# A change to a kernel

A Trainium2 kernel in raw Bass. Each change is traced through the code before it is run; then its result is given, and at the end why.

## The inputs

From the reference program:

~~~python
kernel_name = 'mk_flamingo_gated_d1_seqx_r2_c312c7'
~~~

The reference program's inputs, by name, type and shape:

~~~text
x: float32 [16, 224, 512]
ctx_1024: float32 [16, 750, 512]
g_xattn: float32 [1]
g_ffn: float32 [1]
L0_xattn_Wq: float32 [512, 512]
L0_xattn_Wk: float32 [512, 512]
L0_xattn_Wv: float32 [512, 512]
L0_xattn_Wo: float32 [512, 512]
L0_ffn_w1: float32 [8, 512, 2048]
L0_ffn_b1: float32 [8, 2048]
L0_ffn_w2: float32 [8, 2048, 512]
L0_ffn_b2: float32 [8, 512]
~~~

## The kernel

This version passes the check below. Parts that the changes do not touch are left out, as marked.

~~~python
from contextlib import ExitStack
import concourse.bass as bass
from concourse import mybir
F32 = mybir.dt.float32
F32R = mybir.dt.float32r
I32 = mybir.dt.int32
ALU = mybir.AluOpType
ACT = mybir.ActivationFunctionType
P = 128
HI, LO = 0, 1
TERMS = ((HI, HI), (HI, LO), (LO, HI))
RSQRT_SEED = float(0x5F3759DF)
EPS = 1e-5
def rsqrt_steps(nc, y, v, tmp, var):
    yield lambda: nc.vector.tensor_scalar(v, var, EPS, None, ALU.add)
    yield lambda: nc.vector.tensor_scalar(y.bitcast(I32), v.bitcast(I32), -0.5, RSQRT_SEED, ALU.mult, ALU.add)
    for _ in range(3):
        yield lambda: nc.vector.scalar_tensor_tensor(out=tmp, in0=y, scalar=-0.5, in1=y, op0=ALU.mult, op1=ALU.mult)
        yield lambda: nc.vector.tensor_tensor(tmp, tmp, v, ALU.mult)
        yield lambda: nc.vector.scalar_tensor_tensor(out=y, in0=tmp, scalar=1.5, in1=y, op0=ALU.add, op1=ALU.mult)
LN_STEPS = 2 + 2 + 11
def flamingo_block(nc, io, scr, out):
    B, L, D = io["x"].shape
    KT = D // P
    S = 3 * io["ctxT"].shape[3] // KT
    HEADS = 4
    HD = P // HEADS
    LT = L // 2
    SC = S // 3
    ST = S // 6
    STEPS = KT * 3
    SCALE = float(HD) ** -0.5
    E, C, _, _ = io["w1"].shape
    FC = 2 * P
    T = B * L // E
    NB = T // L
    COPIES = 3
    assert L == 2 * LT and S == 6 * ST and LT <= P and ST <= P and 2 * L <= 512
    assert T == NB * L and NB == 2 and KT == 4 and T <= 512 and C % 2 == 0 and C >= 4 and E >= 3
    assert B >= 8 and B % 4 == 0 and STEPS == 12
    FILL = [(0, "K", 0), (0, "V", 4), (1, "K", 1), (1, "O", 0), (1, "Q", 2), (2, "K", 2), (2, "O", 1), (2, "V", 5),
            (3, "K", 3), (4, "K", 4), (4, "Q", 3), (5, "K", 5), (5, "T", 0), (5, "T", 1), (6, "K", 6), (6, "U", 0),
            (6, "U", 1), (7, "K", 7), (7, "Q", 0), (7, "S", 0), (7, "V", 0), (8, "K", 8), (8, "V", 1), (9, "K", 9),
            (10, "K", 10), (10, "Q", 1), (10, "V", 2), (11, "K", 11), (11, "V", 3)]
    OWN = [("K", i) for i in range(8)] + [("V", 4), ("V", 5), ("Q", 2)]
    FILL_FIRST = [(0, "K", 8), (1, "K", 11), (2, "T", 0), (2, "T", 1), (3, "Q", 0), (4, "Q", 1), (5, "V", 0), (6, "V", 1),
                  (7, "K", 9), (8, "K", 10)]
    FILL_0 = [f for f in FILL if f[1] in "KQTV" and f[1:] not in (("V", 4), ("V", 5))]
    FILL_0 += [(0, "V", 6), (1, "V", 7), (2, "V", 4), (2, "V", 5)]
    FILL_LAST = [f for f in FILL if f[1] == "O" or f[1:] in OWN]
    FILL_LAST += [(2, "Q", 3), (4, "U", 0), (5, "U", 1), (9, "S", 0)]
    FILL_0.sort(key=lambda f: f[0])
    FILL_LAST.sort(key=lambda f: f[0])
    K_FIRST = {8: 1, 11: 2, 9: 3, 10: 4}
    BANK = {(k, i): g % 3 for g, (_, k, i) in enumerate(FILL)}
    BANK_FIRST = {(k, i): g % 3 for g, (_, k, i) in enumerate(FILL_FIRST)}
    BANK_0 = {(k, i): g % 3 for g, (_, k, i) in enumerate(FILL_0)}
    BANK_BESIDE = {(k, i): g % 3 for g, (_, k, i) in enumerate(FILL_LAST)} | {("K", 6): 0, ("K", 7): 2, ("S", 0): 2}
    BANK_LAST = {("O", 0): 0, ("O", 1): 1, ("U", 0): 2, ("U", 1): 3, ("S", 0): 0}
    W_HI = {2: (4,), 3: (5,), 7: (6,), 8: (7,)}
    W_LO = {1: (2,), 2: (3, 4), 3: (5,), 7: (6,), 8: (7,)}
    CTX_HI = {5: 2}
    CTX_LO = {4: 1, 5: 2}
    CTX_SPLITS = {6: 0, 7: 1, 8: 2}
    HIDDEN_AT = {8: (0, 0), 10: (0, 1), 11: (1, 0)}
    def known(b, value):
        return isinstance(b, int) and b == value
    def fills(b):
        if known(b, -1):
            return FILL_FIRST
        if known(b, 0):
            return FILL_0
        if known(b, B - 1):
            return FILL_LAST
        if known(b, B):
            return [f for f in FILL if f[1] in "OU"] + [(11, "S", 0)]
        return FILL
    def fills_at(b, s):
        return [(k, i) for t, k, i in fills(b) if t == s]
    def bank_of(b, kind, i):
        if known(b, 0):
            return BANK_0[kind, i]
        if known(b, B - 1):
            return BANK_BESIDE[kind, i]
        return (BANK_FIRST if known(b, -1) else BANK)[kind, i]
    def target(b, kind, i):
        return {"K": b + (i + 4) // STEPS, "V": b + (i < 4), "Q": b + (i < 2), "T": b + 1}.get(kind, b - 1)
    def nth(kind, b, i):
        if kind == "K":
            return K_FIRST[i] if known(b, -1) else STEPS * b + 4 + i + 1
        return {"V": 6, "Q": KT, "T": 2, "O": 2, "U": 2, "S": 1}[kind] * target(b, kind, i) + (tile_of(i) if kind == "V" else i) + 1
    def tile_of(i):
        return i - 4 if i >= 6 else i
    def attends(b):
        return not isinstance(b, int) or 0 <= b < B
    def follows(b):
        return not isinstance(b, int) or b > 0
    def prepares(b, ahead=1):
        return not isinstance(b, int) or b + ahead < B
    def own(eng):
        eng.nop(nofuse=True)
    def at(eng, sem_, value):
        if not isinstance(value, int) or value > 0:
            eng.wait_ge(sem_, value)
    def alone(eng, sem_, value):
        at(eng, sem_, value)
        own(eng)
    def batches(eng, body):
        body(-1, -1, 1)
        body(0, 0, 0)
        body(1, 0, 1)
        with eng.Fori(0, (B - 4) // 4) as g:
            for h in (1, 2):
                body(4 * g + 2 * h, 2 * g + h, 0)
                body(4 * g + 2 * h + 1, 2 * g + h, 1)
        body(B - 2, (B - 2) // 2, 0)
        body(B - 1, (B - 2) // 2, 1)
        body(B, B // 2, 0)
    def experts(eng, body):
        body(0)
        body(1)
        with eng.Fori(2, E - 1) as e:
            body(e)
        body(E - 1)
    with ExitStack() as ctx:
        def sb(name, shape, dt=F32):
            return ctx.enter_context(nc.sbuf_tensor(name, shape, dt))
        def sem(name):
            return ctx.enter_context(nc.semaphore(name))
        scores_ps = ctx.enter_context(nc.psum_tensor("scores_ps", [P, HEADS, 512], F32))
        heads_ps = ctx.enter_context(nc.psum_tensor("heads_ps", [P, 512], F32))
        fill_ps = ctx.enter_context(nc.psum_tensor("fill_ps", [P, 3, 512], F32))
# ... lines 133 to 139 left out
        v_sb = sb("v_sb", [P, 2, 6, D])
        probs = sb("probs", [P, 3, HEADS, 2 * L])
        x_ln = sb("x_ln", [P, 2, D])
        x_pair = sb("x_pair", [P, 2, 2, D])
        x_res, x1 = x_pair[0:LT, 0], x_pair[0:LT, 1]
        xnT = sb("xnT", [P, 2, KT, L], F32R)
        oT = sb("oT", [P, 2, KT, L], F32R)
        x1T = sb("x1T", [P, KT, L])
        ident = sb("ident", [P, P])
        g_in = sb("g_in", [P, 2])
        gate = sb("gate", [P, 2])
        stats = sb("stats", [LT, 2, 2, 6])
        mv = sb("mv", [LT, 2, 2, 2])
        st_row = sb("st_row", [4, LT])
        nv = sb("nv", [LT, 2, 2])
        ntmp = sb("ntmp", [LT, 2, 2])
        b1 = sb("b1_sb", [P, 2 * C])
        b2 = sb("b2_sb", [P, KT])
        gb2 = sb("gb2", [P, KT])
        HALF = (KT // 2) * D
        probs_flat = probs[:].rearrange("p a h l -> p (a h l)")
        v_flat = [v_sb[:, n].rearrange("p t d -> p (t d)") for n in range(2)]
# ... lines 162 to 164 left out
        IN_PROBS = 5
# ... lines 166 to 176 left out
        hid_hl = ctx_hl[:].rearrange("p c a t s -> p (c a t s)")[:, 0:8 * T].rearrange("p (s a k l) -> p s a k l", s=2, a=2, k=2)
        norm = xnT[:].rearrange("p a t l -> p (a t l)")[:, 0:2 * T].rearrange("p (a l) -> p a l", a=2).bitcast(F32)
        outT = probs_flat[:, 0:KT * T].rearrange("p (t l) -> p t l", t=KT)
        resT = x_pair[:].rearrange("p a t d -> p (a t d)")[:, 0:KT * T].rearrange("p (t l) -> p t l", t=KT)
        y_ps = scores_ps
        hid_ps = [fill_ps[:, 0, :], fill_ps[:, 1, :], fill_ps[:, 2, :], heads_ps[:]]
        def fill_bank(b, kind, i):
            return scores_ps[:, BANK_LAST[kind, i], :] if known(b, B) else fill_ps[:, bank_of(b, kind, i), :]
        def ctx_chunk(c, a):
            return ctx_hl[:, c, a].rearrange("p t s -> p (t s)")
# ... lines 187 to 190 left out
        s_x_in, s_xr_in, s_g_in, s_gate = sem("x_in"), sem("xr_in"), sem("g_in_s"), sem("gate_s")
        s_ident = sem("ident_s")
        s_xn = sem("xn_ready")
        s_x1 = sem("x1_ready")
        s_ln = [sem("ln_x_step"), sem("ln_x1_step")]
        full = {k: sem(f"full_{k}") for k in "TKVQOUS"}
        hi = {k: sem(f"hi_{k}") for k in "TKQ"}
        done = {k: sem(f"done_{k}") for k in "TKVQUS"}
# ... lines 199 to 203 left out
        s_scores, s_probs, s_av = sem("scores_full"), sem("probs_ready"), sem("av_done")
        s_o_hi, s_o_lo = sem("oT_hi"), sem("oT_lo")
        s_stat_st, s_x1T_st = sem("stat_stored"), sem("x1T_stored")
# ... lines 207 to 216 left out
        def chunk_place(par, c):
            return (3 * par + c) % 2
        def chunk_round(h, par, c):
            return 3 * h + (3 * par + c) // 2
        @block.sync
        def _(sp):
            def load_ctx(n, h, par, c):
                alone(sp, s_ctx_lo, 3 * n + c - 1)
                place = chunk_place(par, c)
                sp.dma_start(ctx_raw[:, place], io["ctxT"][bass.ds(n, 1), c].rearrange("a p s -> p (a s)")
                             ).then_inc(s_ctx_in[place], 16)
            def load_x(dst, b, s):
                sp.dma_start(dst, io["x"][bass.ds(b, 1)].rearrange("a (t p) d -> p (a t) d", p=LT)).then_inc(s, 16)
            def gather_k(b, i):
                r = i % 4
                alone(sp, s_k_st[r], 16 * (3 * b + 2 + i // 4))
                alone(sp, s_scores, STEPS * b + i + 1)
                for t, half in enumerate((HI, LO, HI)):
                    sp.dma_start(k_st3[t * HD:(t + 1) * HD, r].bitcast(F32),
                                 scr["k"][r, half].rearrange("(j p) s -> p j s", p=HD)).then_inc(s_k_in[r], 16)
            def gather_q(b, i):
                n, r = target(b, "Q", i), i % 2
                alone(sp, s_q_st[r], 16 * (2 * n + i // 2 + 1))
                alone(sp, s_scores, STEPS * n + 3 * (i - 2) + 3)
                for t, half in enumerate((HI, HI, LO)):
                    sp.dma_start(q_st3[t * HD:(t + 1) * HD, r].bitcast(F32),
                                 scr["q"][r, half].rearrange("(j p) l -> p j l", p=HD)).then_inc(s_q_in[r], 16)
            def load_w(n):
                sp.dma_start(w_raw[n], io[f"W{'KQVO'[n // 2]}T"][n % 2]).then_inc(s_w_in[n], 16)
            def body(b, h, par):
                nh, npar = (h, 1) if par == 0 else (h + 1, 0)
                for s in range(STEPS):
# ... lines 249 to 254 left out
                    if not known(b, -1) and prepares(b) and s in (1, 2, 7):
                        load_ctx(b + 1, nh, npar, {1: 0, 2: 1, 7: 2}[s])
                    if s == 8 and attends(b):
                        alone(sp, s_x1, 2 * b)
                        load_x(x_res, b, s_xr_in)
                    if s == 9 and prepares(b, 2):
                        alone(sp, full["T"], nth("T", b, 1))
                        load_x(x_ln[0:LT], b + 2, s_x_in)
                    for kind, i in fills_at(b, s):
                        if kind == "K":
                            gather_k(b, i)
                    for kind, i in fills_at(b, s):
# ... lines 267 to 282 left out
            def load_norm(e):
                if known(e, 0):
                    alone(sp, full["Q"], KT * B)
                    alone(sp, s_stat_st, 16 * NB)
                if known(e, 1):
                    alone(sp, s_stat_st, 16 * B)
                alone(sp, s_normed, 2 * e)
                for m in range(2):
                    for i in range(NB):
                        sp.dma_start(norm[:, m, i * L:(i + 1) * L],
                                     scr["stat"][m, bass.ds((e * NB + i) * L, L)].partition_broadcast(P)
                                     ).then_inc(s_norm_in, 16)
            def load_w1(e, c):
                alone(sp, s_ew_lo[1], C * e + c - 1)
                sp.dma_start(w1_raw_flat[c % 2], io["w1"][bass.ds(e, 1), c].rearrange("a p f -> p (a f)")
                             ).then_inc(s_ew_in[1, c % 2], 16)
            def load_w2(e, c):
                alone(sp, s_ew_lo[2], C * e + c - 1)
                if known(e, 0) and c == 1:
                    for r in range(4):
                        alone(sp, s_k_in[r], 16 * COPIES * (STEPS // 4) * B)
                sp.dma_start(w2_raw_flat[c % 2], io["w2"][bass.ds(e, 1), c].rearrange("a p d -> p (a d)")
                             ).then_inc(s_ew_in[2, c % 2], 16)
            def load_b1(e):
                alone(sp, s_gelu, 2 * C * e)
                sp.dma_start(b1[:], io["b1"][bass.ds(e, 1)].rearrange("a p f -> p (a f)")).then_inc(s_b1_in, 16)
            def expert_start():
                alone(sp, s_av, STEPS * (B - 1))
                load_w2(0, 0)
                load_w1(0, 0)
                load_w1(0, 1)
                load_xt(0)
                load_b1(0)
            def expert(e):
                for c in range(C):
# ... lines 318 to 329 left out
                    if c == 5:
                        if known(e, 0):
                            alone(sp, s_x1T_st, 16 * B)
                            alone(sp, full["S"], B)
                        alone(sp, s_out, KT * e)
                        for i in range(NB):
                            sp.dma_start(resT[:, :, i * L:(i + 1) * L],
# ... lines 337 to 359 left out
        def _(pool):
# ... lines 361 to 364 left out
            def store_q(b, i):
                n, r = target(b, "Q", i), i % 2
                alone(pool, done["Q"], nth("Q", b, i))
                alone(pool, s_q_in[r], 16 * COPIES * (2 * n + i // 2))
                pool.dma_start(scr["q"][r].rearrange("h p l -> p h l"), q_stage[:, r].bitcast(F32)
                               ).then_inc(s_q_st[r], 16)
            def store_k(b, i):
                r = i % 4
                alone(pool, done["K"], nth("K", b, i))
                alone(pool, s_k_in[r], 16 * COPIES * (3 * b + 1 + i // 4))
                pool.dma_start(scr["k"][r].rearrange("h p s -> p h s"), k_stage[:, r].bitcast(F32)
                               ).then_inc(s_k_st[r], 16)
            def body(b, h, par):
                for _, kind, i in fills(b):
# ... lines 379 to 384 left out
                        pool.dma_start(scr["x1T"][bass.ds(b - 1, 1)].rearrange("a p t l -> p (a t) l"), x1T[:]
                                       ).then_inc(s_x1T_st, 16)
                    if kind == "S":
                        alone(pool, done["S"], b)
                        pool.dma_start(scr["stat"][:, bass.ds((b - 1) * L, L)].rearrange("m (t p) -> m t p", p=LT), st_row[:]
                                       ).then_inc(s_stat_st, 16)
            batches(pool, body)
            with pool.Fori(0, E - 1) as e:
                alone(pool, s_out, KT * e + KT)
                pool.dma_start(out[bass.ds(e, 1)].rearrange("a p t l -> p (a t) l"), outT).then_inc(s_stored, 16)
            pool.wait_ge(s_stat_st, 16 * B)
            pool.wait_ge(s_x1T_st, 16 * B)
            for r in range(4):
                pool.wait_ge(s_k_st[r], 16 * 3 * B)
            for r in range(2):
                pool.wait_ge(s_q_st[r], 16 * 2 * B)
            pool.wait_ge(s_stored, 16 * (E - 1))
        @block.tensor
        def _(pe):
            def three_terms(out_, lhsT, rhs, halves=None):
                for kt in range(KT):
                    if halves is not None and kt % (KT // 2) == 0:
                        pe.wait_ge(s_w_lo, halves + 2 * kt // KT + 1)
                    for t, (a, c) in enumerate(TERMS):
                        last = pe.matmul(out_, lhsT(kt, a), rhs(kt, c), start=(kt == 0 and t == 0),
                                         stop=(kt == KT - 1 and t == 2))
                return last
# ... lines 412 to 451 left out
            def fill(b, kind, i):
# ... lines 453 to 476 left out
                    last = three_terms(ps[0:ST, :], lambda kt, a: ctx_hl[:, c, a, kt, r * ST:(r + 1) * ST],
                                       lambda kt, a: w["V"][:, a, kt, :], **first)
                elif kind == "Q":
                    if i == 0:
                        pe.wait_ge(done["T"], nth("T", b, 1))
                    first = {}
                    if known(b, -1) and i == 0:
                        first = {"halves": 2}
# ... lines 485 to 491 left out
                    last = three_terms(ps[0:LT, :], lambda kt, a: oT[:, a, kt, i * LT:(i + 1) * LT],
                                       lambda kt, a: w["O"][:, a, kt, :])
                elif kind == "S":
                    pe.wait_ge(s_ln[1], LN_STEPS * b)
                    last = pe.transpose(ps[0:4, 0:LT], mv[:, 1].rearrange("p m t -> p (m t)"), ident[0:LT, 0:LT])
                else:
                    pe.wait_ge(s_x1, 2 * (b - 1) + i + 1)
                    for kt in range(KT):
                        last = pe.transpose(ps[:, kt * LT:(kt + 1) * LT], x1[:, i, kt * P:(kt + 1) * P], ident[0:LT, 0:LT])
                last.then_inc(full[kind], 1)
            def body(b, h, par):
                for s in range(STEPS):
# ... lines 504 to 536 left out
            def y(e, c):
# ... lines 538 to 540 left out
                if c == 0:
                    at(pe, s_out, KT * e)
                    if known(e, 0):
                        pe.wait_ge(s_x1, 2 * B)
                        pe.wait_ge(done["U"], 2 * B)
                        pe.wait_ge(done["S"], B)
                for dt in range(KT):
                    for k in range(2):
                        for t, (a, d) in enumerate(TERMS):
# ... lines 550 to 553 left out
            def expert(e):
                for c in range(C + 1):
                    for k in range(2):
                        if c < C and not (known(e, 0) and c < 3):
                            hidden(e, c, k)
                    if c > 0:
                        y(e, c - 1)
# ... lines 561 to 564 left out
        def _(act):
            def ctx_hi(n, h, par, c):
                act.wait_ge(s_ctx_in[chunk_place(par, c)], 16 * (chunk_round(h, par, c) + 1))
                at(act, full["K"], STEPS * (n - 1) + 9 + c + 1)
                at(act, full["V"], 6 * (n - 1) + 2 * (c + 1))
                nc.scalar.copy(ctx_chunk(c, HI), ctx_raw[:, chunk_place(par, c)]).then_inc(s_ctx_hi, 1)
            def w_hi(n):
                act.wait_ge(s_w_in[n], 16)
                nc.scalar.copy(w["KQVO"[n // 2]][:, HI, (n % 2) * KT // 2:(n % 2 + 1) * KT // 2, :],
                               w_raw_3d[n]).then_inc(s_w_hi, 1)
            def sigmoid(b, s):
                act.wait_ge(s_scores, STEPS * b + s + 1)
                at(act, s_av, STEPS * b + s - 2)
                if known(b, 0) and s == 0:
                    act.wait_ge(s_w_lo, IN_PROBS)
                nc.scalar.activation(probs[0:ST, s % 3], scores_ps[0:ST, :, 0:2 * L], ACT.Sigmoid,
                                     scale=SCALE).then_inc(s_probs, 1)
            def o_hi(b, mt):
                act.wait_ge(s_av, STEPS * b + 3 * mt + 3)
                if mt == 0:
                    at(act, full["O"], 2 * b)
                nc.scalar.copy(oT[:, HI, mt, :], heads_ps[:, 0:L]).then_inc(s_o_hi, 1)
            def leave(b, kind, i):
                if kind == "O":
                    return
                act.wait_ge(full[kind], nth(kind, b, i))
                ps = fill_bank(b, kind, i)
                n = target(b, kind, i)
                if kind == "T":
                    if i == 0:
                        at(act, full["Q"], KT * n)
                    nc.scalar.copy(xnT[:, HI, :, i * LT:(i + 1) * LT],
                                   ps[:, 0:KT * LT].rearrange("p (t l) -> p t l", l=LT)).then_inc(hi["T"], 1)
                elif kind == "K":
                    r = i % 4
                    at(act, s_k_in[r], 16 * COPIES * (3 * b + 1 + i // 4))
                    nc.scalar.copy(k_stage[:, r, HI, :], ps[:, 0:SC]).then_inc(hi["K"], 1)
                elif kind == "Q":
                    at(act, s_q_in[i % 2], 16 * COPIES * (2 * n + i // 2))
                    nc.scalar.copy(q_stage[:, i % 2, HI, :], ps[:, 0:L]).then_inc(hi["Q"], 1)
                elif kind == "S":
                    at(act, s_stat_st, 16 * (b - 1))
                    nc.scalar.copy(st_row[:], ps[0:4, 0:LT]).then_inc(done["S"], 1)
                elif kind == "V":
                    raise AssertionError("values leave by leave_v")
                else:
# ... lines 611 to 614 left out
            def leave_v(b, par, i):
                n, place = target(b, "V", i), par if i >= 4 else 1 - par
                act.wait_ge(full["V"], nth("V", b, i))
                at(act, s_av, STEPS * (n - 1))
                if known(n, 1) and i == 0:
                    act.wait_ge(s_w_lo, 2 * len(w))
                nc.scalar.copy(v_sb[0:ST, place, tile_of(i), :], fill_bank(b, "V", i)[0:ST, :]).then_inc(done["V"], 1)
            def body(b, h, par):
                nh, npar = (h, 1) if par == 0 else (h + 1, 0)
                for s in range(STEPS):
# ... lines 625 to 642 left out
                            nc.scalar.activation(gate[:], g_in[:], ACT.Tanh).then_inc(s_gate, 1)
                    elif s in CTX_SPLITS and prepares(b):
                        ctx_hi(b + 1, nh, npar, CTX_SPLITS[s])
                    if known(b, B - 1):
                        if s == 3:
                            e_hi(0, 1, 0)
                        if s == 6:
# ... lines 650 to 662 left out
            def xt_hi(e):
                at(act, s_hid_full, 2 * C * e)
                if known(e, 0):
                    act.wait_ge(full["Q"], 4 * B)
                for half in range(2):
                    act.wait_ge(s_normed, 2 * e + half + 1)
                    nc.scalar.copy(xt[:, HI, 2 * half:2 * half + 2, :], xt_raw[half]).then_inc(s_xt_hi, 1)
            def e_hi(e, m, c):
                slot = c % 2
                act.wait_ge(s_ew_in[m, slot], 16 * (C // 2 * e + c // 2 + 1))
                if known(e, 0) and c == 0:
                    act.wait_ge(full["V"] if m == 1 else full["K"], (6 if m == 1 else 12) * B)
                if m == 1:
                    at(act, s_hid_full, 2 * (C * e + c - 1))
                    nc.scalar.copy(w1[:, slot, HI], w1_raw[slot]).then_inc(s_ew_hi[1], 1)
                else:
                    at(act, s_y, KT * (C * e + c - 1))
                    nc.scalar.copy(w2[:, slot, HI], w2_raw[slot]).then_inc(s_ew_hi[2], 1)
            def gelu(e, c):
                if c == 0:
                    act.wait_ge(s_b1_in, 16 * (e + 1))
                    if known(e, 0):
                        act.wait_ge(full["T"], 2 * B)
                at(act, s_h_lo, C * e + c)
                for k in range(2):
                    act.wait_ge(s_hid_full, 2 * (C * e + c) + k + 1)
                    nc.scalar.activation(hid[:, k, :], hid_ps[2 * (c % 2) + k][:, 0:T], ACT.Gelu_apprx_tanh,
                                         bias=b1[:, 2 * c + k:2 * c + k + 1]).then_inc(s_gelu, 1)
# ... lines 691 to 707 left out
        def _(dve):
            def ctx_lo(n, par, c):
                dve.wait_ge(s_ctx_hi, 3 * n + c + 1)
                nc.vector.tensor_tensor(ctx_chunk(c, LO), ctx_raw[:, chunk_place(par, c)], ctx_chunk(c, HI).bitcast(F32),
                                        ALU.subtract).then_inc(s_ctx_lo, 1)
            def w_lo(n):
                dve.wait_ge(s_w_hi, n + 1)
                part = w["KQVO"[n // 2]][:, :, (n % 2) * KT // 2:(n % 2 + 1) * KT // 2, :]
                nc.vector.tensor_tensor(part[:, LO], w_raw_3d[n], part[:, HI].bitcast(F32),
                                        ALU.subtract).then_inc(s_w_lo, 1)
            def layernorm(which, n, src, dst, ready, parts=(0, 1, 2)):
                steps = [lambda t=t: nc.vector.bn_stats(stats[:, which, t, :], src[:, t, :]) for t in range(2)]
                steps += [lambda t=t: nc.vector.bn_aggr(mv[:, which, :, t], stats[:, which, t, :]) for t in range(2)]
                steps += list(rsqrt_steps(nc, mv[:, which, 1, :], nv[:, which, :], ntmp[:, which, :], mv[:, which, 1, :]))
                for i, step in enumerate(steps):
                    if (0 if i < 4 else 1) not in parts:
                        continue
                    if i in (2, 3):
                        own(dve)
                    step().then_inc(s_ln[which], 1)
                    dve.wait_ge(s_ln[which], LN_STEPS * n + i + 1)
                for t in range(2 if 2 in parts else 0):
                    last = nc.vector.tensor_scalar(dst[:, t, :], src[:, t, :], mv[:, which, 0, t:t + 1],
                                                   mv[:, which, 1, t:t + 1], ALU.subtract, ALU.mult)
                if 2 in parts:
                    last.then_inc(ready, 1)
            def ln_x(n, *parts):
                if 0 in parts:
                    dve.wait_ge(s_x_in, 16 * (n + 1))
                layernorm(0, n, x_ln[0:LT], x_ln[0:LT], s_xn, parts)
            def ln_x1(b, *parts):
                if 0 in parts:
                    dve.wait_ge(s_x1, 2 * b)
                    at(dve, full["S"], b - 1)
                layernorm(1, b - 1, x1, None, None, parts)
            def o_lo(b, mt):
                dve.wait_ge(s_o_hi, KT * b + mt + 1)
                nc.vector.tensor_tensor(oT[:, LO, mt, :], heads_ps[:, 0:L], oT[:, HI, mt, :].bitcast(F32),
                                        ALU.subtract).then_inc(s_o_lo, 1)
            def leave(b, kind, i):
                ps = fill_bank(b, kind, i)
# ... lines 749 to 770 left out
            def body(b, h, par):
                nh, npar = (h, 1) if par == 0 else (h + 1, 0)
                for s in range(STEPS):
# ... lines 774 to 783 left out
                            ctx_lo(0, 0, CTX_LO[s])
                    elif s in CTX_SPLITS and prepares(b):
                        ctx_lo(b + 1, npar, CTX_SPLITS[s])
                    ln_at = (7, 8) if known(b, B - 1) else (3, 4)
                    if follows(b) and s in ln_at:
                        ln_x1(b, ln_at.index(s))
                    if known(b, 0) and s == 2:
                        ln_x(1, 0, 1, 2)
                    if attends(b) and follows(b) and prepares(b) and s == 0:
                        ln_x(b + 1, 1, 2)
                    if attends(b) and prepares(b, 2) and s == 11:
                        ln_x(b + 2, 0)
                    if known(b, B - 1):
                        if s == 3:
                            e_lo(0, 1, 0)
# ... lines 799 to 813 left out
            def xt_lo(e):
                for half in range(2):
                    dve.wait_ge(s_xt_hi, 2 * e + half + 1)
                    nc.vector.tensor_tensor(xt[:, LO, 2 * half:2 * half + 2, :], xt_raw[half],
                                            xt[:, HI, 2 * half:2 * half + 2, :].bitcast(F32), ALU.subtract
                                            ).then_inc(s_xt_lo, 1)
            def e_lo(e, m, c):
                slot = c % 2
                wm, raw = (w1, w1_raw) if m == 1 else (w2, w2_raw)
                dve.wait_ge(s_ew_hi[m], C * e + c + 1)
                nc.vector.tensor_tensor(wm[:, slot, LO], raw[slot], wm[:, slot, HI].bitcast(F32), ALU.subtract
                                        ).then_inc(s_ew_lo[m], 1)
# ... lines 826 to 836 left out
            def normalise(e):
                dve.wait_ge(s_xt_in, 16 * 2 * NB * (e + 1))
                dve.wait_ge(s_norm_in, 32 * NB * (e + 1))
                bc = [norm[:, m, :].unsqueeze(1).broadcast_to([P, KT // 2, T]) for m in range(2)]
                for half in range(2):
                    nc.vector.tensor_tensor(xt_raw[half], xt_raw[half], bc[0], ALU.subtract).then_inc(s_centred, 1)
                for half in range(2):
                    dve.wait_ge(s_centred, 2 * e + half + 1)
                    nc.vector.tensor_tensor(xt_raw[half], xt_raw[half], bc[1], ALU.mult).then_inc(s_normed, 1)
            def add_bias(e):
                dve.wait_ge(s_b2_in, 16 * (e + 1))
                nc.vector.tensor_scalar(gb2[:], b2[:], gate[:, 1:2], None, ALU.mult).then_inc(s_gb2, 1)
                dve.wait_ge(s_gb2, e + 1)
                dve.wait_ge(s_res_in, 16 * NB * (e + 1))
                for dt in range(KT):
                    nc.vector.tensor_scalar(resT[:, dt, :], resT[:, dt, :], gb2[:, dt:dt + 1], None, ALU.add
                                            ).then_inc(s_res, 1)
            def leave_y(e):
                at(dve, s_stored, 16 * e)
                if known(e, 0):
                    dve.wait_ge(s_av, STEPS * B)
                for dt in range(KT):
                    dve.wait_ge(s_y, KT * (C * (e + 1) - 1) + dt + 1)
                    dve.wait_ge(s_res, KT * e + dt + 1)
                    nc.vector.scalar_tensor_tensor(out=outT[:, dt, :], in0=y_ps[:, dt, 0:T], scalar=gate[:, 1:2],
                                                   in1=resT[:, dt, :], op0=ALU.mult, op1=ALU.add).then_inc(s_out, 1)
# ... lines 863 to 877 left out
            ctx_lo(0, 0, 0)
            w_lo(0)
            w_lo(1)
            ln_x(0, 0, 1, 2)
            batches(dve, body)
            experts(dve, expert)
            leave_y(E - 1)
def build(nc, io, out):
    B, L, D = io["x"].shape
    S = 3 * io["ctxT"].shape[3] * 128 // D
    scr = {
        "k": nc.dram_tensor("k_scr", (4, 2, 128, S // 3), F32).ap(),
        "q": nc.dram_tensor("q_scr", (2, 2, 128, L), F32).ap(),
        "x1T": nc.dram_tensor("x1T_scr", (B, 128, D // 128, L), F32).ap(),
        "stat": nc.dram_tensor("stat_scr", (2, B * L), F32).ap(),
    }
    flamingo_block(nc, io, scr, out)
def kernel(x, ctx_1024, g_xattn, g_ffn, L0_xattn_Wq, L0_xattn_Wk, L0_xattn_Wv, L0_xattn_Wo, L0_ffn_w1, L0_ffn_b1,
           L0_ffn_w2, L0_ffn_b2):
    import numpy as np
    import concourse.bacc as bacc
    from concourse import mybir as mb
    from concourse.bass_utils import run_bass_kernel_spmd
    E, F = L0_ffn_b1.shape
    D = L0_ffn_b2.shape[1]
    B, S, _ = ctx_1024.shape
    def halves(wt):
        return np.asarray(wt).T.reshape(2, 2, 128, D).transpose(0, 2, 1, 3).reshape(2, 128, 2 * D)
    laid = {
        "x": x,
        "ctxT": np.asarray(ctx_1024).reshape(B, 3, S // 3, 4, 128).transpose(0, 1, 4, 3, 2).reshape(B, 3, 128, 4 * S // 3),
        "g_xattn": g_xattn,
        "g_ffn": g_ffn,
        "WQT": halves(L0_xattn_Wq),
        "WKT": halves(L0_xattn_Wk),
        "WVT": halves(L0_xattn_Wv),
        "WOT": halves(L0_xattn_Wo),
        "w1": np.asarray(L0_ffn_w1).reshape(E, 4, 128, F // 256, 256).transpose(0, 3, 2, 1, 4).reshape(E, F // 256, 128, 1024),
        "b1": np.asarray(L0_ffn_b1).reshape(E, F // 128, 128).transpose(0, 2, 1),
        "w2": np.asarray(L0_ffn_w2).reshape(E, F // 256, 2, 128, D).transpose(0, 1, 3, 2, 4).reshape(E, F // 256, 128, 2 * D),
        "b2": np.asarray(L0_ffn_b2).reshape(E, D // 128, 128).transpose(0, 2, 1),
    }
    nc = bacc.Bacc("TRN2", target_bir_lowering=False, num_devices=1)
    arrays, io = {}, {}
    for name, a in laid.items():
        a = np.ascontiguousarray(np.asarray(a))
        arrays[f"{name}_in"] = a
        io[name] = nc.dram_tensor(f"{name}_in", a.shape, mb.dt.from_np(a.dtype), kind="ExternalInput").ap()
    out = nc.dram_tensor("out", (E, 128, D // 128, x.shape[0] * x.shape[1] // E), mb.dt.from_np(np.asarray(x).dtype), kind="ExternalOutput").ap()
    build(nc, io, out)
    r = run_bass_kernel_spmd(nc, [arrays], core_ids=[0])
    y = np.asarray(r.results[0]["out"]).reshape(E, 128, D // 128, B // E, x.shape[1])
    return np.ascontiguousarray(y.transpose(0, 3, 4, 2, 1)).reshape(x.shape)
~~~

## The check

Each version is built for the chip and then run in the instruction-level simulator with its race detector on. The run must end, and the outputs must be finite and agree with the reference within bounds. A version can fail by a data race, a semaphore race, a deadlock, NaN or inf, wrong values, a read of memory that it has not written, or a refusal by the build. The simulator fills memory that was never written with NaN and refuses most reads of bytes that still belong to an earlier tile. The race detector takes semaphore waits and drains, with what follows from them, as order. Queue order serves between TensorE's matmuls and transposes, except in the row-tile case below; on another engine it does not order a compute instruction's write after an earlier compute instruction's read, whatever the distance. It also counts as data races, when nothing orders them, two engines on one PSUM bank and 32-partition quadrant, reads included; two matmuls from different row tiles of one tiling mode into one bank and quadrant; and two Pool instructions in which different Q7 cores both read or both write the same 16 partitions, the cores being counted from each operand's start partition. A wait on an engine's compute instruction covers its earlier compute instructions. Most reads of SBUF or PSUM bytes last written under another tensor's name are refused, padding included.

## Change 1, to the kernel above

~~~diff
--- before.py
+++ after.py
@@ -18,7 +18,7 @@
         yield lambda: nc.vector.scalar_tensor_tensor(out=tmp, in0=y, scalar=-0.5, in1=y, op0=ALU.mult, op1=ALU.mult)
         yield lambda: nc.vector.tensor_tensor(tmp, tmp, v, ALU.mult)
         yield lambda: nc.vector.scalar_tensor_tensor(out=y, in0=tmp, scalar=1.5, in1=y, op0=ALU.add, op1=ALU.mult)
-LN_STEPS = 2 + 2 + 11
+RSQRT_STEPS = 11
 def flamingo_block(nc, io, scr, out):
     B, L, D = io["x"].shape
     KT = D // P
@@ -39,14 +39,14 @@
     assert T == NB * L and NB == 2 and KT == 4 and T <= 512 and C % 2 == 0 and C >= 4 and E >= 3
     assert B >= 8 and B % 4 == 0 and STEPS == 12
     FILL = [(0, "K", 0), (0, "V", 4), (1, "K", 1), (1, "O", 0), (1, "Q", 2), (2, "K", 2), (2, "O", 1), (2, "V", 5),
-            (3, "K", 3), (4, "K", 4), (4, "Q", 3), (5, "K", 5), (5, "T", 0), (5, "T", 1), (6, "K", 6), (6, "U", 0),
-            (6, "U", 1), (7, "K", 7), (7, "Q", 0), (7, "S", 0), (7, "V", 0), (8, "K", 8), (8, "V", 1), (9, "K", 9),
+            (3, "K", 3), (4, "K", 4), (4, "Q", 3), (5, "K", 5), (6, "K", 6), (6, "U", 0),
+            (6, "U", 1), (7, "K", 7), (7, "Q", 0), (7, "V", 0), (7, "S", 0), (8, "K", 8), (8, "V", 1), (9, "K", 9),
             (10, "K", 10), (10, "Q", 1), (10, "V", 2), (11, "K", 11), (11, "V", 3)]
     OWN = [("K", i) for i in range(8)] + [("V", 4), ("V", 5), ("Q", 2)]
     FILL_FIRST = [(0, "K", 8), (1, "K", 11), (2, "T", 0), (2, "T", 1), (3, "Q", 0), (4, "Q", 1), (5, "V", 0), (6, "V", 1),
                   (7, "K", 9), (8, "K", 10)]
-    FILL_0 = [f for f in FILL if f[1] in "KQTV" and f[1:] not in (("V", 4), ("V", 5))]
-    FILL_0 += [(0, "V", 6), (1, "V", 7), (2, "V", 4), (2, "V", 5)]
+    FILL_0 = [f for f in FILL if f[1] in "KQVS" and f[1:] not in (("V", 4), ("V", 5))]
+    FILL_0 += [(0, "V", 6), (1, "V", 7), (1, "S", 1), (2, "V", 4), (2, "V", 5)]
     FILL_LAST = [f for f in FILL if f[1] == "O" or f[1:] in OWN]
     FILL_LAST += [(2, "Q", 3), (4, "U", 0), (5, "U", 1), (9, "S", 0)]
     FILL_0.sort(key=lambda f: f[0])
@@ -88,7 +88,9 @@
     def nth(kind, b, i):
         if kind == "K":
             return K_FIRST[i] if known(b, -1) else STEPS * b + 4 + i + 1
-        return {"V": 6, "Q": KT, "T": 2, "O": 2, "U": 2, "S": 1}[kind] * target(b, kind, i) + (tile_of(i) if kind == "V" else i) + 1
+        if kind == "S":
+            return 1 if i == 1 else b + 2
+        return {"V": 6, "Q": KT, "T": 2, "O": 2, "U": 2}[kind] * target(b, kind, i) + (tile_of(i) if kind == "V" else i) + 1
     def tile_of(i):
         return i - 4 if i >= 6 else i
     def attends(b):
@@ -140,8 +142,10 @@
         v_sb = sb("v_sb", [P, 2, 6, D])
         probs = sb("probs", [P, 3, HEADS, 2 * L])
         x_ln = sb("x_ln", [P, 2, D])
-        x_pair = sb("x_pair", [P, 2, 2, D])
-        x_res, x1 = x_pair[0:LT, 0], x_pair[0:LT, 1]
+        x_t = sb("x_t", [P, KT, L])
+        x_mr = sb("x_mr", [P, 2, L])
+        x_res = sb("x_res", [LT, 2, D])
+        x1 = x_res
         xnT = sb("xnT", [P, 2, KT, L], F32R)
         oT = sb("oT", [P, 2, KT, L], F32R)
         x1T = sb("x1T", [P, KT, L])
@@ -150,7 +154,7 @@
         gate = sb("gate", [P, 2])
         stats = sb("stats", [LT, 2, 2, 6])
         mv = sb("mv", [LT, 2, 2, 2])
-        st_row = sb("st_row", [4, LT])
+        st_row = sb("st_row", [8, LT])
         nv = sb("nv", [LT, 2, 2])
         ntmp = sb("ntmp", [LT, 2, 2])
         b1 = sb("b1_sb", [P, 2 * C])
@@ -177,7 +181,7 @@
         hid_hl = ctx_hl[:].rearrange("p c a t s -> p (c a t s)")[:, 0:8 * T].rearrange("p (s a k l) -> p s a k l", s=2, a=2, k=2)
         norm = xnT[:].rearrange("p a t l -> p (a t l)")[:, 0:2 * T].rearrange("p (a l) -> p a l", a=2).bitcast(F32)
         outT = probs_flat[:, 0:KT * T].rearrange("p (t l) -> p t l", t=KT)
-        resT = x_pair[:].rearrange("p a t d -> p (a t d)")[:, 0:KT * T].rearrange("p (t l) -> p t l", t=KT)
+        resT = v_flat[1][:, 0:KT * T].rearrange("p (t l) -> p t l", t=KT)
         y_ps = scores_ps
         hid_ps = [fill_ps[:, 0, :], fill_ps[:, 1, :], fill_ps[:, 2, :], heads_ps[:]]
         def fill_bank(b, kind, i):
@@ -192,7 +196,10 @@
         s_ident = sem("ident_s")
         s_xn = sem("xn_ready")
         s_x1 = sem("x1_ready")
-        s_ln = [sem("ln_x_step"), sem("ln_x1_step")]
+        s_bn, s_aggr = [sem("bn_x"), sem("bn_x1")], [sem("aggr_x"), sem("aggr_x1")]
+        s_rsqrt, s_mv0 = sem("rsqrt_step"), sem("mv_cleared")
+        s_xT_in, s_mr_in, s_x_cent, s_x_norm = sem("xT_in"), sem("x_mr_in"), sem("x_centred"), sem("x_normed")
+        s_x_hi, s_x_lo = sem("xnT_hi"), sem("xnT_lo")
         full = {k: sem(f"full_{k}") for k in "TKVQOUS"}
         hi = {k: sem(f"hi_{k}") for k in "TKQ"}
         done = {k: sem(f"done_{k}") for k in "TKVQUS"}
@@ -255,11 +262,25 @@
                     if not known(b, -1) and prepares(b) and s in (1, 2, 7):
                         load_ctx(b + 1, nh, npar, {1: 0, 2: 1, 7: 2}[s])
                     if s == 8 and attends(b):
-                        alone(sp, s_x1, 2 * b)
-                        load_x(x_res, b, s_xr_in)
-                    if s == 9 and prepares(b, 2):
-                        alone(sp, full["T"], nth("T", b, 1))
+                        alone(sp, full["U"], 2 * b)
+                        alone(sp, s_bn[1], 2 * b)
+                        load_x(x_res[:], b, s_xr_in)
+                    if known(b, -1) and s == 4:
+                        alone(sp, full["T"], 2)
+                        load_x(x_ln[0:LT], 1, s_x_in)
+                    if s == (1 if known(b, 0) else 0) and attends(b) and prepares(b, 2):
+                        alone(sp, s_bn[0], 2 * (b + 1))
                         load_x(x_ln[0:LT], b + 2, s_x_in)
+                    if s == 0 and attends(b) and prepares(b):
+                        alone(sp, s_x_lo, b)
+                        sp.dma_start(x_t[:], io["xT"][bass.ds(b + 1, 1)].rearrange("a p t l -> p (a t) l")
+                                     ).then_inc(s_xT_in, 16)
+                    if s == 3 and attends(b) and prepares(b):
+                        alone(sp, s_stat_st, 16 * (b + 1))
+                        alone(sp, s_x_lo, b)
+                        for m in range(2):
+                            sp.dma_start(x_mr[:, m, :], scr["stat"][m, bass.ds((b + 1) * L, L)].partition_broadcast(P)
+                                         ).then_inc(s_mr_in, 16)
                     for kind, i in fills_at(b, s):
                         if kind == "K":
                             gather_k(b, i)
@@ -283,14 +304,14 @@
             def load_norm(e):
                 if known(e, 0):
                     alone(sp, full["Q"], KT * B)
-                    alone(sp, s_stat_st, 16 * NB)
+                    alone(sp, s_stat_st, 16 * (NB + 2))
                 if known(e, 1):
-                    alone(sp, s_stat_st, 16 * B)
+                    alone(sp, s_stat_st, 16 * (B + 2))
                 alone(sp, s_normed, 2 * e)
                 for m in range(2):
                     for i in range(NB):
                         sp.dma_start(norm[:, m, i * L:(i + 1) * L],
-                                     scr["stat"][m, bass.ds((e * NB + i) * L, L)].partition_broadcast(P)
+                                     scr["stat"][2 + m, bass.ds((e * NB + i + 3) * L, L)].partition_broadcast(P)
                                      ).then_inc(s_norm_in, 16)
             def load_w1(e, c):
                 alone(sp, s_ew_lo[1], C * e + c - 1)
@@ -330,7 +351,7 @@
                     if c == 5:
                         if known(e, 0):
                             alone(sp, s_x1T_st, 16 * B)
-                            alone(sp, full["S"], B)
+                            alone(sp, s_av, STEPS * B)
                         alone(sp, s_out, KT * e)
                         for i in range(NB):
                             sp.dma_start(resT[:, :, i * L:(i + 1) * L],
@@ -385,14 +406,15 @@
                         pool.dma_start(scr["x1T"][bass.ds(b - 1, 1)].rearrange("a p t l -> p (a t) l"), x1T[:]
                                        ).then_inc(s_x1T_st, 16)
                     if kind == "S":
-                        alone(pool, done["S"], b)
-                        pool.dma_start(scr["stat"][:, bass.ds((b - 1) * L, L)].rearrange("m (t p) -> m t p", p=LT), st_row[:]
+                        alone(pool, done["S"], nth("S", b, i))
+                        slot = 1 if i == 1 else b + 2
+                        pool.dma_start(scr["stat"][:, bass.ds(slot * L, L)].rearrange("m (t p) -> m t p", p=LT), st_row[:]
                                        ).then_inc(s_stat_st, 16)
             batches(pool, body)
             with pool.Fori(0, E - 1) as e:
                 alone(pool, s_out, KT * e + KT)
                 pool.dma_start(out[bass.ds(e, 1)].rearrange("a p t l -> p (a t) l"), outT).then_inc(s_stored, 16)
-            pool.wait_ge(s_stat_st, 16 * B)
+            pool.wait_ge(s_stat_st, 16 * (B + 2))
             pool.wait_ge(s_x1T_st, 16 * B)
             for r in range(4):
                 pool.wait_ge(s_k_st[r], 16 * 3 * B)
@@ -477,8 +499,10 @@
                     last = three_terms(ps[0:ST, :], lambda kt, a: ctx_hl[:, c, a, kt, r * ST:(r + 1) * ST],
                                        lambda kt, a: w["V"][:, a, kt, :], **first)
                 elif kind == "Q":
-                    if i == 0:
-                        pe.wait_ge(done["T"], nth("T", b, 1))
+                    if i == 0 and known(b, -1):
+                        pe.wait_ge(done["T"], 2)
+                    elif i == 0:
+                        pe.wait_ge(s_x_lo, n)
                     first = {}
                     if known(b, -1) and i == 0:
                         first = {"halves": 2}
@@ -492,8 +516,8 @@
                     last = three_terms(ps[0:LT, :], lambda kt, a: oT[:, a, kt, i * LT:(i + 1) * LT],
                                        lambda kt, a: w["O"][:, a, kt, :])
                 elif kind == "S":
-                    pe.wait_ge(s_ln[1], LN_STEPS * b)
-                    last = pe.transpose(ps[0:4, 0:LT], mv[:, 1].rearrange("p m t -> p (m t)"), ident[0:LT, 0:LT])
+                    pe.wait_ge(s_rsqrt, RSQRT_STEPS * (nth("S", b, i) + 1))
+                    last = pe.transpose(ps[0:8, 0:LT], mv[:].rearrange("p w m t -> p (w m t)"), ident[0:LT, 0:LT])
                 else:
                     pe.wait_ge(s_x1, 2 * (b - 1) + i + 1)
                     for kt in range(KT):
@@ -543,7 +567,7 @@
                     if known(e, 0):
                         pe.wait_ge(s_x1, 2 * B)
                         pe.wait_ge(done["U"], 2 * B)
-                        pe.wait_ge(done["S"], B)
+                        pe.wait_ge(done["S"], B + 2)
                 for dt in range(KT):
                     for k in range(2):
                         for t, (a, d) in enumerate(TERMS):
@@ -591,8 +615,6 @@
                 ps = fill_bank(b, kind, i)
                 n = target(b, kind, i)
                 if kind == "T":
-                    if i == 0:
-                        at(act, full["Q"], KT * n)
                     nc.scalar.copy(xnT[:, HI, :, i * LT:(i + 1) * LT],
                                    ps[:, 0:KT * LT].rearrange("p (t l) -> p t l", l=LT)).then_inc(hi["T"], 1)
                 elif kind == "K":
@@ -603,8 +625,8 @@
                     at(act, s_q_in[i % 2], 16 * COPIES * (2 * n + i // 2))
                     nc.scalar.copy(q_stage[:, i % 2, HI, :], ps[:, 0:L]).then_inc(hi["Q"], 1)
                 elif kind == "S":
-                    at(act, s_stat_st, 16 * (b - 1))
-                    nc.scalar.copy(st_row[:], ps[0:4, 0:LT]).then_inc(done["S"], 1)
+                    at(act, s_stat_st, 16 * (nth("S", b, i) - 1))
+                    nc.scalar.copy(st_row[:], ps[0:8, 0:LT]).then_inc(done["S"], 1)
                 elif kind == "V":
                     raise AssertionError("values leave by leave_v")
                 else:
@@ -643,6 +665,10 @@
                             nc.scalar.activation(gate[:], g_in[:], ACT.Tanh).then_inc(s_gate, 1)
                     elif s in CTX_SPLITS and prepares(b):
                         ctx_hi(b + 1, nh, npar, CTX_SPLITS[s])
+                    if s == 5 and attends(b) and prepares(b):
+                        act.wait_ge(s_x_norm, b + 1)
+                        act.wait_ge(full["Q"], KT * (b + 1))
+                        nc.scalar.copy(xnT[:, HI], x_t[:]).then_inc(s_x_hi, 1)
                     if known(b, B - 1):
                         if s == 3:
                             e_hi(0, 1, 0)
@@ -682,7 +708,7 @@
                 if c == 0:
                     act.wait_ge(s_b1_in, 16 * (e + 1))
                     if known(e, 0):
-                        act.wait_ge(full["T"], 2 * B)
+                        act.wait_ge(s_bn[0], 2 * B)
                 at(act, s_h_lo, C * e + c)
                 for k in range(2):
                     act.wait_ge(s_hid_full, 2 * (C * e + c) + k + 1)
@@ -715,31 +741,56 @@
                 part = w["KQVO"[n // 2]][:, :, (n % 2) * KT // 2:(n % 2 + 1) * KT // 2, :]
                 nc.vector.tensor_tensor(part[:, LO], w_raw_3d[n], part[:, HI].bitcast(F32),
                                         ALU.subtract).then_inc(s_w_lo, 1)
-            def layernorm(which, n, src, dst, ready, parts=(0, 1, 2)):
-                steps = [lambda t=t: nc.vector.bn_stats(stats[:, which, t, :], src[:, t, :]) for t in range(2)]
-                steps += [lambda t=t: nc.vector.bn_aggr(mv[:, which, :, t], stats[:, which, t, :]) for t in range(2)]
-                steps += list(rsqrt_steps(nc, mv[:, which, 1, :], nv[:, which, :], ntmp[:, which, :], mv[:, which, 1, :]))
-                for i, step in enumerate(steps):
-                    if (0 if i < 4 else 1) not in parts:
-                        continue
-                    if i in (2, 3):
-                        own(dve)
-                    step().then_inc(s_ln[which], 1)
-                    dve.wait_ge(s_ln[which], LN_STEPS * n + i + 1)
-                for t in range(2 if 2 in parts else 0):
-                    last = nc.vector.tensor_scalar(dst[:, t, :], src[:, t, :], mv[:, which, 0, t:t + 1],
-                                                   mv[:, which, 1, t:t + 1], ALU.subtract, ALU.mult)
-                if 2 in parts:
-                    last.then_inc(ready, 1)
-            def ln_x(n, *parts):
-                if 0 in parts:
-                    dve.wait_ge(s_x_in, 16 * (n + 1))
-                layernorm(0, n, x_ln[0:LT], x_ln[0:LT], s_xn, parts)
-            def ln_x1(b, *parts):
-                if 0 in parts:
-                    dve.wait_ge(s_x1, 2 * b)
-                    at(dve, full["S"], b - 1)
-                layernorm(1, b - 1, x1, None, None, parts)
+            def bn(which, n, src):
+                for t in range(2):
+                    nc.vector.bn_stats(stats[:, which, t, :], src[:, t, :]).then_inc(s_bn[which], 1)
+            def aggr(which, n):
+                dve.wait_ge(s_bn[which], 2 * (n + 1))
+                for t in range(2):
+                    own(dve)
+                    nc.vector.bn_aggr(mv[:, which, :, t], stats[:, which, t, :]).then_inc(s_aggr[which], 1)
+            def rsqrt(k, *aggregated):
+                for which, n in aggregated:
+                    dve.wait_ge(s_aggr[which], 2 * (n + 1))
+                var = mv[:, :, 1, :]
+                for i, step in enumerate(rsqrt_steps(nc, nv[:], var, ntmp[:], var)):
+                    step().then_inc(s_rsqrt, 1)
+                    dve.wait_ge(s_rsqrt, RSQRT_STEPS * k + i + 1)
+            def ln_first():
+                dve.wait_ge(s_x_in, 16)
+                bn(0, 0, x_ln[0:LT])
+                nc.vector.memset(mv[:], 0.0).then_inc(s_mv0, 1)
+                dve.wait_ge(s_mv0, 1)
+                aggr(0, 0)
+                rsqrt(0, (0, 0))
+                for t in range(2):
+                    last = nc.vector.tensor_scalar(x_ln[0:LT, t, :], x_ln[0:LT, t, :], mv[:, 0, 0, t:t + 1],
+                                                   mv[:, 0, 1, t:t + 1], ALU.subtract, ALU.mult)
+                last.then_inc(s_xn, 1)
+            def bn_x(n):
+                dve.wait_ge(s_x_in, 16 * (n + 1))
+                bn(0, n, x_ln[0:LT])
+            def bn_x1(b):
+                dve.wait_ge(s_x1, 2 * b)
+                bn(1, b - 1, x1)
+            def moments(b, i=0):
+                k = nth("S", b, i)
+                at(dve, full["S"], k - 1)
+                new = [(0, 1 if i == 1 else b + 2)] if attends(b) and (i == 1 or prepares(b, 2)) else []
+                new += [(1, b - 1)] if follows(b) else []
+                for which, n in new:
+                    aggr(which, n)
+                rsqrt(k, *new)
+            def x_norm(n):
+                dve.wait_ge(s_xT_in, 16 * n)
+                dve.wait_ge(s_mr_in, 32 * n)
+                bc = [x_mr[:, m, :].unsqueeze(1).broadcast_to([P, KT, L]) for m in range(2)]
+                nc.vector.tensor_tensor(x_t[:], x_t[:], bc[0], ALU.subtract).then_inc(s_x_cent, 1)
+                dve.wait_ge(s_x_cent, n)
+                nc.vector.tensor_tensor(x_t[:], x_t[:], bc[1], ALU.mult).then_inc(s_x_norm, 1)
+            def x_lo(n):
+                dve.wait_ge(s_x_hi, n)
+                nc.vector.tensor_tensor(xnT[:, LO], x_t[:], xnT[:, HI].bitcast(F32), ALU.subtract).then_inc(s_x_lo, 1)
             def o_lo(b, mt):
                 dve.wait_ge(s_o_hi, KT * b + mt + 1)
                 nc.vector.tensor_tensor(oT[:, LO, mt, :], heads_ps[:, 0:L], oT[:, HI, mt, :].bitcast(F32),
@@ -784,15 +835,19 @@
                             ctx_lo(0, 0, CTX_LO[s])
                     elif s in CTX_SPLITS and prepares(b):
                         ctx_lo(b + 1, npar, CTX_SPLITS[s])
-                    ln_at = (7, 8) if known(b, B - 1) else (3, 4)
-                    if follows(b) and s in ln_at:
-                        ln_x1(b, ln_at.index(s))
-                    if known(b, 0) and s == 2:
-                        ln_x(1, 0, 1, 2)
-                    if attends(b) and follows(b) and prepares(b) and s == 0:
-                        ln_x(b + 1, 1, 2)
-                    if attends(b) and prepares(b, 2) and s == 11:
-                        ln_x(b + 2, 0)
+                    if known(b, 0) and s == 0:
+                        bn_x(1)
+                        moments(0, 1)
+                    if s == (3 if known(b, 0) else 2) and attends(b) and prepares(b, 2):
+                        bn_x(b + 2)
+                    if s == (7 if known(b, B - 1) else 3) and follows(b):
+                        bn_x1(b)
+                    if s == 4 and attends(b) and prepares(b):
+                        x_norm(b + 1)
+                    if s == 5 and attends(b) and prepares(b):
+                        x_lo(b + 1)
+                    if s == (8 if known(b, B - 1) else 5) and (attends(b) or known(b, B)):
+                        moments(b)
                     if known(b, B - 1):
                         if s == 3:
                             e_lo(0, 1, 0)
@@ -878,7 +933,7 @@
             ctx_lo(0, 0, 0)
             w_lo(0)
             w_lo(1)
-            ln_x(0, 0, 1, 2)
+            ln_first()
             batches(dve, body)
             experts(dve, expert)
             leave_y(E - 1)
@@ -889,7 +944,7 @@
         "k": nc.dram_tensor("k_scr", (4, 2, 128, S // 3), F32).ap(),
         "q": nc.dram_tensor("q_scr", (2, 2, 128, L), F32).ap(),
         "x1T": nc.dram_tensor("x1T_scr", (B, 128, D // 128, L), F32).ap(),
-        "stat": nc.dram_tensor("stat_scr", (2, B * L), F32).ap(),
+        "stat": nc.dram_tensor("stat_scr", (4, (B + 3) * L), F32).ap(),
     }
     flamingo_block(nc, io, scr, out)
 def kernel(x, ctx_1024, g_xattn, g_ffn, L0_xattn_Wq, L0_xattn_Wk, L0_xattn_Wv, L0_xattn_Wo, L0_ffn_w1, L0_ffn_b1,
@@ -905,6 +960,7 @@
         return np.asarray(wt).T.reshape(2, 2, 128, D).transpose(0, 2, 1, 3).reshape(2, 128, 2 * D)
     laid = {
         "x": x,
+        "xT": np.asarray(x).reshape(B, -1, D // 128, 128).transpose(0, 3, 2, 1),
         "ctxT": np.asarray(ctx_1024).reshape(B, 3, S // 3, 4, 128).transpose(0, 1, 4, 3, 2).reshape(B, 3, 128, 4 * S // 3),
         "g_xattn": g_xattn,
         "g_ffn": g_ffn,
~~~

### Trace

1. Hunks in order.
   - `LN_STEPS` becomes `RSQRT_STEPS = 11`. `FILL` loses T and reorders S and V 0; `FILL_0` gains S and `(1, "S", 1)`; `nth` gives S its own count.
   - Buffers: new `x_t`, `x_mr` and `x_res` (also `x1`); `st_row` has 8 rows; `resT` moves to `v_flat[1]`.
   - Semaphores: `s_ln` is replaced by `s_bn`, `s_aggr`, `s_rsqrt`, `s_mv0` and the x_t chain.
   - sync: new loads of x_res, x_ln, x_t and x_mr; `load_norm` reads stat rows 2 and 3, three slots later.
   - gpsimd: stat slots. PE: Q waits on `s_x_lo`, and S transposes 8 columns. ACT: copies x_t to xnT HI. DVE: `bn`, `aggr`, `rsqrt`, `moments`, `x_norm`, `x_lo`.
   - DRAM: `stat` is (4, (B+3)L), and `xT` is a new input.

2. S counts. b=0 gives nth 1 (i=1) and 2 (i=0), b=1 gives 3, and b=B gives B+2. The final waits `16 * (B + 2)` and `done["S"], B + 2` match. Slots run from 1 to B+2 within B+3. x statistics of batch n go to slot n: slot 1 for n=1, and b+2 for n=b+2. x1 statistics of batch b-1 go to slot b+2, so batch m is at m+3, which is what `e * NB + i + 3` reads. For e=0, batches 0 and 1 sit in slots 3 and 4, stored as DMAs 3 and 4; `16 * (NB + 2)` is 64. These close.

3. S layout. `mv[:].rearrange("p w m t -> p (w m t)")` gives rows w, m, t. The 8 rows go to `[4, 2, LT]`, so rows 0 and 1 are the mean and second statistic of x, and 2 and 3 those of x1. The order agrees with both readers.

4. Is `s_rsqrt` counted right? `ln_first` runs k=0 and ends at 11. `moments(0, 1)` has k=1 and ends at 22, and PE waits `11 * (1 + 1)`. A middle trip b=5 has k=7, ends at 88, and PE waits 88. Every step waits for the preceding one, which the Trainium skill requires for a Vector read after write. Closed.

5. Is `mv` initialised before the full-width steps? `memset(mv[:], 0.0)` is awaited through `s_mv0` before `aggr(0, 0)`. The unused x1 entries start at 0, and EPS keeps them positive. No NaN follows.

6. What does `rsqrt` leave, and where? The signature is `rsqrt_steps(nc, y, v, tmp, var)`. Its first step writes `v = var + EPS`; the seed and the three Newton rounds write only `tmp` and `y`. The old call passed y = `mv[:, which, 1, :]` and v = `nv[:, which, :]`, so mv held the reciprocal root. The new call is `rsqrt_steps(nc, nv[:], var, ntmp[:], var)`: y is nv and v is mv's variance. After 11 steps nv holds 1/sqrt(var+EPS), while mv holds var+EPS.

7. Does anything read nv afterwards? `ln_first` multiplies by `mv[:, 0, 1, t:t + 1]`. The S transpose takes `mv[:]`. No printed reader takes nv outside the steps. For a row of variance 1.2 the factor is 1.2 instead of 0.913; for variance 0.9 it is 0.9 instead of 1.054. Batch 0's xnT, later x_mr and the expert norm all carry this factor. The numbers stay finite.

8. x_t chain, b=0. The load waits `s_x_lo >= 0`, then `x_norm(1)` waits 16 and 32. ACT waits `s_x_norm >= 1` and `full["Q"] >= 4`; Q 3 of batch 0 is filled at s=4, so the old xnT has been read. `x_lo(1)` follows `s_x_hi >= 1`, and PE's Q 0 at s=7 waits `s_x_lo >= 1`. For b=1 the reload waits `s_x_lo >= 1`, which covers the ACT and DVE reads. x_mr is gated by `s_stat_st >= 16 * (b + 1)` and `s_x_lo >= b`. Closed.

9. x_ln reuse. `alone(sp, s_bn[0], 2 * (b + 1))` loads batch b+2 over batch b+1. `bn_x(1)` raises the count from 2 to 4, yet at b=0 the load waits only for 2, already reached in `ln_first`. Does another wait cover it? At s=0 `gather_k(0, 0)` waits `s_k_st[0] >= 32`, whose second store follows `done["K"]` for K 0. If DVE issues that leave after `bn_x(1)`, a wait on it covers the earlier reads. The DVE body's leave loop is in the lines left out, so this is not settled. For b=1 and later, `bn_x(b + 1)` ran at an early step of the preceding trip, and the late K gathers cover it. A race is possible at b=0 only.

10. x_res and resT. The x_res load waits `full["U"] >= 2b` and `s_bn[1] >= 2b`, covering the PE and DVE reads of x1. The later in-place x1 writers are in omitted lines. resT in `v_flat[1]` waits `s_av >= STEPS * B`, after the last reads of the values. `add_bias` writes it after `s_res_in`, and a reload waits `s_out`.

11. New operands. DVE uses SBUF tensors starting at partition 0. The ACT evacuation of `ps[0:8, 0:LT]` fits one bank and a legal engine. The transpose input `mv` is [LT, 8] with an LT-square identity. `broadcast_to` is the form already used for norm. Nothing here is refused by a printed rule.

12. Weighing. The swapped `y` and `v` are certain on every schedule: the normalisation multiplies by variance plus EPS where 1/sqrt is needed, feeding both layer norms. Only vanishing gates or variances very near 1 could hide it. The weak `s_bn[0]` threshold at b=0 is a possible race that rests on an omitted order. The forecast is finite but wrong values.

Verdict before the run: it gives wrong values (chance of passing: 4 in 100).

### Result

The version failed with a data race.

~~~text
RaceCondition: Single-core race (core 0)
WRITE(x_ln) without proper synchronization with prior op READ(x_ln) which is DVE instruction #39, but this WRITE is only synchronized with DVE instructions through #38. The current op is SDMA packets on HWDGE queue of SP (qSPDynamicHW) engines 0,1,2,3,4,5,6,7,8,9,10,11,12,13,14,15 (#38 on engine 0).
Prior Instruction I-11747 : DVE BNStats wait:S[x_in]>=32 out=[dt.float32@stats_set:[[24, 112], [1, 6]]] in=[dt.float32@x_ln_set:[[1024, 112], [1, 512]]]  update:S[bn_x]++1
Current Instruction I-123 :  SP DMACopy out=[dt.float32@x_ln_set:[[1024, 112], [512, 2], [1, 512]]] in=[dt.float32@x_in_set+229376:[[512, 112], [57344, 2], [1, 512]]] queue=qSPDynamicHW mode=Copy oob_is_err=True cce_op=AluOpType.bypass single_packet=False ant_dge_precooked=True  update:S[x_in]+=16
~~~

## Trying a fix

Step 9 found it: `WRITE(x_ln)` is the batch 2 load in `body(0)`, whose `alone` stops at `s_bn[0]` 2, while #39 belongs to `bn_x(1)`, ending at 4. Batch b+1 needs 2 * (b + 2). Step 6's swapped `y` and `v` in `rsqrt` need mending too.

~~~diff
--- before.py
+++ after.py
@@ -270,5 +270,5 @@
                         load_x(x_ln[0:LT], 1, s_x_in)
                     if s == (1 if known(b, 0) else 0) and attends(b) and prepares(b, 2):
-                        alone(sp, s_bn[0], 2 * (b + 1))
+                        alone(sp, s_bn[0], 2 * (b + 2))
                         load_x(x_ln[0:LT], b + 2, s_x_in)
                     if s == 0 and attends(b) and prepares(b):
@@ -754,5 +754,5 @@
                     dve.wait_ge(s_aggr[which], 2 * (n + 1))
                 var = mv[:, :, 1, :]
-                for i, step in enumerate(rsqrt_steps(nc, nv[:], var, ntmp[:], var)):
+                for i, step in enumerate(rsqrt_steps(nc, var, nv[:], ntmp[:], var)):
                     step().then_inc(s_rsqrt, 1)
                     dve.wait_ge(s_rsqrt, RSQRT_STEPS * k + i + 1)
~~~

At b=0 the load now waits for 4, reached by `bn_x(1)` at step 0; later trips wait for counts reached in the preceding trip, so no cycle appears. With `y` as the variance slot, `mv` again holds the reciprocal root for every reader. Entries not aggregated anew stay positive and reach only unread slots. The remaining risk is a fault in orders that rest on left-out lines, such as writers of `x_res`. Chance of passing: 80 in 100.

The patched version passed the check.

The run confirms that the two hunks together pass; neither was tested alone, so the `rsqrt` hunk rests on the code, and the patched version was not run on a chip. Waiting for the reads of the batch being overwritten cures the race and keeps the whole change. It gives up only the unsafe overlap of the batch 2 load with the `bn_x(1)` reads.

## Why change 1 failed

The deciding rule is the check's: between a DVE read and a DMA write, only waits, drains and what follows from them give order. The count that the wait needs comes from the code.

In the kernel before the change, `alone(sp, full["T"], nth("T", b, 1))` protected the reload: the T transposes read the normalised rows after DVE had finished with them.

The hazard is real on a chip. The Trainium skill's architecture page, "The Big Picture", states that engines run in parallel and are ordered only by semaphores, so the DMA could replace batch 1 before its statistics are taken. How often that happens was not run.

The trace in hindsight. Step 9 found the right line and the right shortfall, then left it open on "If DVE issues that leave after `bn_x(1)`". The message settles that: the load is ordered only after DVE instructions through #38, and #39 is the first read of `bn_x(1)`. Step 12 ranked the race below the wrong values, and its forecast missed the failure that was reported. A possible accidental cover through `gather_k(0, 0)`, which rested on an order not printed, was no reason to rank it low. A race is also reported while the run proceeds, while the outputs are compared only once it has ended.

Steps 6 and 7 stand by the code. The failing run did not show those values, and the patched version changed both lines at once, so no run shows them alone. The swap plays no part in the reported race.

To carry over. When a buffer reload is moved to a new reader's semaphore, compute the count after the last read of the batch being overwritten, not the one before it, and compare it with the wait on the first trip, where little other ordering exists.
